# A change to a kernel

A Trainium2 kernel in raw Bass. Each change is traced through the code before it is run; then its result is given, and at the end why.

## The inputs

From the reference program:

~~~python
kernel_name = 'mk_flamingo_gated_d4_seqx_r8_5f686c'
~~~

The reference program's inputs, by name, type and shape:

~~~text
x: float32 [8, 128, 512]
ctx_4096: float32 [8, 128, 512]
mask_BxSxS2_bk0: bool [8, 128, 128]
g_xattn: float32 [4]
g_ffn: float32 [4]
L0_xattn_position_bias: float32 [32, 128, 128]
L0_xattn_ln_weight: float32 [512]
L0_xattn_w_q: float32 [4096, 512]
L0_xattn_w_k: float32 [4096, 512]
L0_xattn_w_v: float32 [4096, 512]
L0_xattn_w_out: float32 [512, 4096]
L0_ffn_W_base: float32 [512, 512]
L0_ffn_b_base: float32 [512]
L0_ffn_W_router: float32 [8, 512]
L0_ffn_A_stack: float32 [8, 16, 512]
L0_ffn_B_stack: float32 [8, 512, 16]
L1_xattn_Wq: float32 [1536, 512]
L1_xattn_Wk: float32 [384, 512]
L1_xattn_Wv: float32 [384, 512]
L1_xattn_Wo: float32 [512, 1536]
L1_ffn_W_base: float32 [512, 512]
L1_ffn_b_base: float32 [512]
L1_ffn_W_gate: float32 [8, 512]
L1_ffn_A: float32 [8, 16, 512]
L1_ffn_B: float32 [8, 512, 16]
L2_xattn_Wq: float32 [512, 512]
L2_xattn_bq: float32 [512]
L2_xattn_Wk: float32 [512, 512]
L2_xattn_bk: float32 [512]
L2_ffn_weight_q: int32 [512, 512]
L2_ffn_scale: float32 [512, 8]
L2_ffn_zp: float32 [512, 8]
L2_ffn_bias: float32 [512]
L3_xattn_Wq: float32 [512, 512]
L3_xattn_bq: float32 [512]
L3_xattn_Wk: float32 [512, 128]
L3_xattn_bk: float32 [128]
L3_xattn_Wv: float32 [512, 128]
L3_xattn_bv: float32 [128]
L3_xattn_Wo: float32 [512, 512]
L3_xattn_bo: float32 [512]
L3_ffn_w_gate: float32 [256, 512]
L3_ffn_s_wgate: float32 [256]
L3_ffn_w_up: float32 [256, 512]
L3_ffn_s_wup: float32 [256]
L3_ffn_w_down: float32 [512, 256]
L3_ffn_s_wdown: float32 [512]
L3_ffn_inv_gate: float32 [512]
L3_ffn_inv_up: float32 [512]
L3_ffn_inv_inter: float32 [256]
~~~

## The kernel

This version passes the check below. Parts that the changes do not touch are left out, as marked.

~~~python
from contextlib import ExitStack
from collections import namedtuple
import concourse.bass as bass
from concourse import mybir
F32 = mybir.dt.float32
F32R = mybir.dt.float32r
BF16 = mybir.dt.bfloat16
U8 = mybir.dt.uint8
U32 = mybir.dt.uint32
I32 = mybir.dt.int32
ALU = mybir.AluOpType
ACT = mybir.ActivationFunctionType
AX_X = mybir.AxisListType.X
P = 128
NB = 8
D = 512
DC = D // P
NPAIR = NB // 2
PT2 = 2 * P
EPS = 1e-5
BIG = 1e30
# ... lines 22 to 29 left out
KV3, G3, HD3 = 8, 4, 16
# ... lines 31 to 34 left out
U3 = 2 * G3
# ... lines 36 to 38 left out
NGROUP = 64
L0F, L1X, L1F, L2X, L2F, L3X, L3F = range(1, 8)
# ... lines 41 to 47 stand in the diff
UNITS_2, COPIES_2 = 2 * STEP_UNITS + V_UNITS, 2 * STEP_COPIES + V_UNITS
UNITS_ALL = UNITS_0 + (NHP - 1) * STEP_UNITS + (NHP // 2 - 1) * V_UNITS
# ... lines 50 to 56 stand in the diff
Step = namedtuple("Step", "p par turn units copies")
def step_at(p):
# ... lines 59 to 62 left out
def steps(eng, body):
    body(step_at(0))
    with eng.Fori(0, NHP // 2 - 2) as it:
        body(Step(2 * it + 1, 1, it + 1, UNITS_0 + STEP_UNITS + UNITS_2 * it, COPIES_0 + STEP_COPIES + COPIES_2 * it))
        body(Step(2 * it + 2, 0, it + 2, UNITS_0 + UNITS_2 + UNITS_2 * it, COPIES_0 + COPIES_2 + COPIES_2 * it))
# ... lines 68 to 73 stand in the diff
        def S(name):
            if name not in sems:
                sems[name] = ctx.enter_context(nc.semaphore(name))
            return sems[name]
        def sb(stack, name, shape, dt=F32):
            return stack.enter_context(nc.sbuf_tensor(name, shape, dt))
        banks2 = [ctx.enter_context(nc.psum_tensor(f"banks{k}", [P, 2, 512], F32)) for k in range(4)]
        def bank(n):
            return banks2[n // 2][:, n % 2, :]
        x_res = sb(ctx, "x_res", [P, NB, D])
        ident = sb(ctx, "ident", [P, P])
        iota8 = sb(ctx, "iota8", [P, NE])
        neg_half = sb(ctx, "neg_half", [P, NB])
        gates = sb(ctx, "gates", [P, 8])
        ln_w = sb(ctx, "ln_w", [P, DC])
        stat = sb(ctx, "stat", [P, NB, 6])
        mv = sb(ctx, "mv", [P, NB, 2])
        ve = sb(ctx, "ve", [P, NB])
        rstd = sb(ctx, "rstd", [P, NB])
        ctx_a = ExitStack()
        ctx_w = ExitStack()
        c_raw = sb(ctx_w, "c_raw", [P, DC, NB * P])
# ... lines 96 to 99 left out
        w_raw, w_part = {}, {}
# ... lines 101 to 121 left out
        diag = sb(ctx_w, "diag", [P, NB, P])
# ... lines 123 to 127 left out
        madd = sb(ctx_a, "madd", [P, NB, P])
        pbias = sb(ctx_a, "pbias", [P, 2, 2, P])
        nmA = sb(ctx_a, "nmA", [P, 2, 4])
        smA = sb(ctx_a, "smA", [P, 2, 4])
        rsA = sb(ctx_a, "rsA", [P, 2, 4])
        mask_raw = sb(ctx_a, "mask_raw", [P, NB, P], U8)
        by_chunk = lambda m: [w[:].rearrange("p (c n) -> p c n", c=DC) for w in w_part[m]]
        by_head = lambda m: [w[:].rearrange("p (h n) -> p h n", h=2) for w in w_part[m]]
        wk_, wv_, wo_, wo_final = by_chunk("k"), by_chunk("v"), by_head("o"), by_head("k")
        wq_ = [w[:].rearrange("p (s c n) -> p s c n", s=7, c=2) for w in w_part["q"]]
# ... lines 138 to 145 stand in the diff
        ffn = {}
        ctx_g = ExitStack()
# ... lines 148 to 185 left out
        cTpp = [sb(ctx_g, "cT_part0", [P, DC, PT2], F32R), cT_lo]
# ... lines 187 to 245 left out
        wk2 = [sb(ctx_p, f"wk2_{l}", [P, DC, D], F32R) for l in range(2)]
# ... lines 247 to 249 left out
        w2q = sb(ctx_p, "w2q", [P, DC, D], I32)
        sc2 = sb(ctx_p, "sc2", [P, DC, D])
        zp2 = sb(ctx_p, "zp2", [P, DC, D])
# ... lines 253 to 287 left out
        x_dram = A["x"].rearrange("b s d -> s b d")
# ... lines 289 to 299 left out
        def pairs_split(eng, body, third, fourth, end):
            with eng.Fori(0, NPAIR - 2) as i:
                body(i, False)
            third()
            body(NPAIR - 2, False)
            fourth()
            body(NPAIR - 1, True)
            end()
        nothing = lambda: None
# ... lines 309 to 312 left out
        def _(sp):
            def load(slot, source):
                sp.dma_start(w_raw[slot][:, 0:source.shape[1]], source).then_inc(S(f"w{slot}_ld"), 16)
# ... lines 316 to 319 left out
            sp.dma_start(w_raw["k"][:, K_PARTS[0]], A["w0k"][0][:, K_PARTS[0]]).then_inc(S("k0_ld"), 16)
# ... lines 321 to 332 stand in the diff
            sp.dma_start(ln_w[:], A["ln_w"]).then_inc(S("g_loaded"), 16)
# ... lines 334 to 336 left out
            sp.wait_ge(S("pj"), K_UNITS)
            load("k", A["w0k"][1])
# ... lines 339 to 342 left out
            def head_pair(s):
# ... lines 344 to 346 left out
                if par == 0:
                    sp.wait_ge(S("pj"), units)
                    if is_step(p, NHP - 2):
                        sp.dma_start(x_raw[:], x_dram).then_inc(S("g_loaded"), 16)
# ... lines 351 to 355 left out
                sp.wait_ge(S("pj"), units + K_UNITS)
# ... lines 357 to 371 left out
            def load_ctx(i):
                sp.dma_start(cTp[:], A["ctxT"][:, :, bass.ds(i * PT2, PT2)]).then_inc(S("cT_ld"), 16)
# ... lines 374 to 396 left out
            sp.dma_start(w2q[:], A["w2q"]).then_inc(S("f2_ld"), 16)
            for c in range(DC):
                for h in range(2):
                    g = 2 * c + h
                    for t, n in ((sc2, "sc2"), (zp2, "zp2")):
                        sp.dma_start(t[h * NGROUP:(h + 1) * NGROUP, c, :],
                                     A[n][g:g + 1, :].to_broadcast([NGROUP, D])).then_inc(S("f2_ld"), 16)
# ... lines 404 to 424 left out
            with sp.Fori(0, NB) as b:
                sp.wait_ge(S("res"), NB * L3F + b + 1)
                sp.dma_start(out_dram[:, b, :], x_res[:, b, :]).then_inc(S("stored"), 16)
            sp.wait_ge(S("stored"), 16 * NB)
        @block.gpsimd
        def _(pool):
            pool.memset(neg_half[:], -0.5)
            pool.memset(ident[:], 0.0)
            pool.iota(iota8[:], pattern=[[1, NE]], base=0, channel_multiplier=0, allow_small_or_imprecise_dtypes=True)
            pool.drain()
            pool.affine_select(out=ident[:], in_=ident[:], compare_op=ALU.not_equal, fill=1.0, base=0,
                               pattern=[[-1, P]], channel_multiplier=1).then_inc(S("const_ready"), 1)
            def split(slot, n):
                pool.wait_ge(S(f"w{slot}_hi"), n + PARTS_0[slot])
                pool.tensor_tensor(w_part[slot][1][:], w_raw[slot][:], w_part[slot][0][:].bitcast(F32),
# ... lines 440 to 446 stand in the diff
                v = V_PARTS[c]
                pool.wait_ge(S("wv_hi"), c + 1)
                pool.tensor_tensor(w_part["v"][1][:, v], w_raw["v"][:, v], w_part["v"][0][:, v].bitcast(F32),
# ... lines 450 to 461 stand in the diff
                if is_step(p, NHP - 1):
                    return
                split("q", p + 1)
                split("o", p)
                split("k", p + 2)
                if par == 0 and not is_step(p, NHP - 2):
                    split("v", turn)
            steps(pool, head_pair)
            def rsqrt(n):
                pool.wait_ge(S("var_ready"), n + 1)
                pool.tensor_tensor(rstd[:, 0:2], ve[:, 0:2], neg_half[:, 0:2], ALU.pow).then_inc(S("rstd_ready"), 1)
            def add_bias(L, i, t, js=(0, 1)):
                for j in js:
                    pool.wait_ge(S("res"), NB * L + 2 * i + j - 1)
                    pool.tensor_tensor(xb[:, j, :], x_res[:, 2 * i + j, :], t[:], ALU.add).then_inc(S("xb_ready"), 1)
# ... lines 477 to 544 left out
            pool.tensor_tensor(kmask2[:], kmask[:, 0], kmask[:, 1], ALU.add).then_inc(S("kmask_ready"), 1)
            pairs_ahead(pool, ffn_pool(L2F, tb["f2"]))
            def f3_rsqrt(n):
                pool.wait_ge(S("f3_var"), n + 1)
                pool.tensor_tensor(rstd[:, 2:4], ve[:, 2:4], neg_half[:, 2:4], ALU.pow).then_inc(S("f3_rstd"), 1)
            def f3_smooth(n, j, w):
                pool.wait_ge(S("f3_xh"), 2 * n + j + 1)
                pool.tensor_tensor(xs[:, j, w, :], xh[:, j, :], inv3[:, w, :], ALU.mult).then_inc(S("f3_xs"), 1)
            pool.wait_ge(S("f3_ld"), 9 * 16)
            pool.wait_ge(S("tb_ready"), 2)
            def x3_divide(U, h):
                k = slice(4 * h, 4 * h + 4)
                pool.wait_ge(S("x3_rs"), 2 * U + h + 1)
                pool.tensor_tensor(p3[:, U % 3, k], p3[:, U % 3, k], rs[:, U % 3, k].unsqueeze(2).to_broadcast([P, 4, P]),
                                   ALU.mult).then_inc(S(f"x3_p{h}"), 1)
# ... lines 560 to 597 left out
        def _(act):
            def context_chunk(c, t=slice(0, NB * P), part=""):
                act.wait_ge(S(f"c{c}{part}_loaded"), 16)
                act.activation(cT[0][:, c, t], c_raw[:, c, t], ACT.Copy).then_inc(S("c_hi"), 1)
            def round_w(slot, n):
                act.wait_ge(S(f"w{slot}_ld"), 16 * (n + 1))
                act.activation(w_part[slot][0][:], w_raw[slot][:], ACT.Copy).then_inc(S(f"w{slot}_hi"), 1)
            def round_part(slot, t):
                act.activation(w_part[slot][0][:, t], w_raw[slot][:, t], ACT.Copy).then_inc(S(f"w{slot}_hi"), 1)
            def store_half(dst, src, done):
                act.wait_ge(S("pj"), done)
                act.activation(dst, src, ACT.Copy).then_inc(S("pj_out"), 1)
            def store_keys(h, half, src, done):
                store_half(kT[:, h, half * HT:(half + 1) * HT], src, done)
            def store_v(b, src, done):
                store_half(vA[:, b, :], src, done)
            def round_q(n):
                act.wait_ge(S("q_sum"), n + 1)
                act.activation(w_part["q"][0][:], w_raw["q"][:], ACT.Copy).then_inc(S("wq_hi"), 1)
            act.wait_ge(S("k0_ld"), 16)
# ... lines 618 to 631 stand in the diff
                t = slice(k * P, (k + 1) * P)
                if k == NPAIR - 1:
                    act.wait_ge(S("xw_ready"), 3 * k + 2)
                    act.activation(xT[0][:, 0:2, :, t], stage[k][:, 0:2], ACT.Copy).then_inc(S("x_prep"), 1)
                    act.wait_ge(S("xw_ready"), 3 * k + 3)
                    act.activation(xT[0][:, 2:, :, t], stage[k][:, 2:], ACT.Copy).then_inc(S("x_prep"), 1)
                    return
# ... lines 639 to 659 stand in the diff
            act.wait_ge(S("x_split"), NPAIR + 1)
            store_half(q_at(0, 1), bank(0), K_UNITS + V_UNITS + 1)
            def exps(p, g):
                act.wait_ge(S("m_ready"), 4 * p + g + 1)
                for t in range(4):
                    e = act.activation(sA[:, g % 2, t, :], sA[:, g % 2, t, :], ACT.Exp, bias=nmA[:, g % 2, t:t + 1],
                                       scale=-1.0, accum_out=smA[:, g % 2, t:t + 1])
                e.then_inc(S("e_done"), 1)
            def store_pT(p, g):
                act.wait_ge(S("tp"), 4 * p + g + 1)
                act.activation(pTA[:, g % 2, :], bank(4), ACT.Copy).then_inc(S("pT_ready"), 1)
            def store_at(p, g):
                act.wait_ge(S("pv"), 4 * p + g + 1)
                act.activation(atT[0][:, g % 2, :], bank(5), ACT.Copy).then_inc(S("at_hi"), 1)
# ... lines 674 to 712 left out
            def store_xnT(L, i, js=(0, 1), banks=(0, 1)):
                for j in js:
                    act.wait_ge(S("tr"), NB * (L - 1) + 2 * i + j + 1)
                    src, t = bank(banks[j]).rearrange("p (c t) -> p c t", c=DC), slice(j * P, (j + 1) * P)
                    if L in WHOLE:
                        act.activation(xnT[:, :, t], src, ACT.Copy).then_inc(S("xnT_ready"), 1)
                    if L in PARTS:
                        act.activation(xnTp[0][:, :, t], src, ACT.Copy).then_inc(S("xnT_hi"), 1)
            def high(part, raw, name):
                act.activation(part[:], raw, ACT.Copy).then_inc(S(name + "_hi"), 1)
# ... lines 723 to 727 left out
            def ffn_act(L):
                second = int(L == L1F)
                def body(i, last):
# ... lines 731 to 734 left out
                    for j in range(2):
                        act.wait_ge(S("ffn_hst"), NB * second + 2 * i + j + 1)
                        act.activation(hsT[:, j, :], bank(2 + j)[:, 256:256 + P], ACT.Copy).then_inc(S("ffn_hsT"), 1)
                    store_next(L, i, last)
                return body
            def x1_act(i, last):
                for c in range(NCH):
# ... lines 742 to 744 left out
                    act.activation(k1[c * BLK:(c + 1) * BLK, G1 - 1].rearrange("p b (s t) -> p b s t", s=2), src[HD1:P],
                                   ACT.Copy).then_inc(S("k1_ready"), 1)
                def queries(kv, c0, c1):
# ... lines 748 to 750 left out
                    for c in range(c0, c1):
                        e = act.activation(q1[c * BLK:(c + 1) * BLK, kv % 2, G1 - 1, :], src[HD1:P, c - c0], ACT.Copy,
                                           scale=float(HD1) ** -0.5)
# ... lines 754 to 870 left out
            def x1_queries(kv):
                k = slice(NCH * P * kv, NCH * P * (kv + 1))
                act.activation(wq1[0][:, :, k], wq1_raw[:, :, k], ACT.Copy).then_inc(S("wq1_hi"), 1)
# ... lines 874 to 892 left out
            act.wait_ge(S("scaled"), 1)
            x2_queries(0)
            x2_context(1)
            def f2_weights():
                act.wait_ge(S("scaled"), 2)
# ... lines 898 to 902 left out
            act.wait_ge(S("scaled"), 3)
            x3_act()
            def round_inner(i):
                act.wait_ge(S("scaled"), (4, 6, 7)[i])
# ... lines 907 to 909 left out
            def round_rows():
                act.wait_ge(S("scaled"), 5)
                for j in range(2):
                    for w in range(2):
                        e = act.activation(qs[:, NPAIR - 1, j, w, :], xs[:, j, w, :], ACT.Copy, bias=ROUND,
                                           scale=rsc[:, j, w:w + 1])
# ... lines 916 to 927 left out
        def _(pe):
# ... lines 929 to 943 left out
            def queries_of(p, m, copies, dst):
                if m == 0:
                    pe.wait_ge(S("wq_lo"), p + 1)
# ... lines 947 to 959 left out
                mm.then_inc(S("pj"), 1)
            for k in range(BUSY):
# ... lines 962 to 972 stand in the diff
                                       stop=c == DC - 1 and n == len(PASSES) - 1)
                    if c == DC - 1:
                        mm.then_inc(S("pj"), 1)
            def turn_x(k):
                for j, b in enumerate((k, k + NPAIR)):
                    if j == 0:
                        pe.wait_ge(S("x_prep"), k + 1)
                    pe.wait_ge(S("xr_ready"), 2 * k + j + 1)
# ... lines 981 to 1011 left out
            def head_pair(s):
# ... lines 1013 to 1033 left out
                def scores(g):
                    half, h = g // 2, g % 2
# ... lines 1036 to 1049 left out
                def attend(g):
                    half, h = g // 2, g % 2
# ... lines 1052 to 1143 left out
            def ffn_pe(L, f):
                w, second = ffn[f], int(L == L1F)
                def body(i, last):
# ... lines 1147 to 1163 left out
                    for j in range(2):
                        pe.wait_ge(S("ffn_hs"), NB * second + 2 * i + j + 1)
                        pe.transpose(bank(2 + j)[:, 256:256 + P], hs[:, j, :], ident[:]).then_inc(S("ffn_hst"), 1)
# ... lines 1167 to 1174 left out
            def x1_pe(i, last):
# ... lines 1176 to 1263 left out
                project(1, 0, 2 * NCH - 1)
                turn_next(L1X, i, last)
# ... lines 1266 to 1280 stand in the diff
            def x2_pe(i, last):
# ... lines 1282 to 1284 left out
                for half in range(2):
                    pe.wait_ge(S("q2_ready"), 2 * i + half + 1)
                    for j in range(2):
                        for c in (2 * half, 2 * half + 1):
                            mm = pe.matmul(bank(6 + j)[:, 0:P], q2[:, c, j * P:(j + 1) * P], k2[:, c, j * P:(j + 1) * P],
                                           start=c == 0, stop=c == DC - 1)
# ... lines 1291 to 1302 stand in the diff
                    pe.matmul(bank(6 + j), pT2[:, j, :], ctk[:, j, :], start=True, stop=True).then_inc(S("x2_out"), 1)
# ... lines 1304 to 1331 left out
            def x3_queries(i, g0, g1, b):
                for g in range(g0, g1):
                    for c in range(DC):
                        mm = pe.matmul(bank(b)[:, (g % 2) * PT2:(g % 2 + 1) * PT2], wq3[:, c, g * P:(g + 1) * P],
                                       xnT[:, c, :], start=c == 0, stop=c == DC - 1)
                    if g % 2 == 1:
                        mm.then_inc(S("q3_mm"), 1)
            def x3_pe():
                def scores(U):
# ... lines 1341 to 1345 left out
                    for half in range(2):
                        rows = slice(half * HALF3, (half + 1) * HALF3)
                        if U > 1:
                            pe.wait_ge(S("x3_e"), 2 * (U - 2) + half + 1)
                        pe.matmul(banks2[2 - U % 2][:, half, :], q3[rows, i % 2, g, j * P:(j + 1) * P], kbd[rows, i % 2, j],
                                  start=True, stop=True).then_inc(S("x3_s"), 1)
                def turn(U):
                    for half in range(2):
                        pe.wait_ge(S(f"x3_p{half}"), U + 1)
# ... lines 1355 to 1357 left out
                def attend(U):
# ... lines 1359 to 1365 left out
                    for half in range(2):
                        pe.wait_ge(S("x3_pT"), 2 * U + half + 1)
# ... lines 1368 to 1393 left out
                def fill_late(i, u):
# ... lines 1395 to 1400 left out
                    if u == 6:
                        x3_project(i, 0, 3, G3)
# ... lines 1403 to 1405 left out
                wait_xnT(L3X, 0, 1)
                x3_keys(0)
# ... lines 1408 to 1416 stand in the diff
                    if u == 7 and i + 2 < NPAIR:
# ... lines 1418 to 1421 left out
                    elif i == NPAIR - 1 and u >= G3:
                        x3_project(i, 0, u - G3, u - G3 + 1)
                    elif i == 0 and u < G3:
                        fill_first(i, u)
                    elif i < NPAIR - 1 and u < G3:
# ... lines 1427 to 1444 left out
            def f3_gate_up(i, j):
                if i > 0:
                    pe.wait_ge(S("f3_g"), 2 * i + j - 1)
                for w in range(2):
                    pe.wait_ge(S("f3_qT"), 4 * i + 2 * j + w + 1)
                    for c in range(DC):
                        for l in range(2):
                            mm = pe.matmul(bank(4 + j)[:, w * I3:(w + 1) * I3], qTs[:, w, c, j * P:(j + 1) * P],
                                           wg3p[l][:, c, w * I3:(w + 1) * I3], start=c == 0 and l == 0,
                                           stop=c == DC - 1 and l == 1)
                mm.then_inc(S("f3_gu"), 1)
# ... lines 1456 to 1473 left out
            ffn_pe(L1F, "f1")
            pe.wait_ge(S("wq2_lo"), 1)
# ... lines 1476 to 1483 stand in the diff
            pe.wait_ge(S("x3_ld"), 7 * 16)
# ... lines 1485 to 1487 left out
            f3_gate_up(0, 0)
            f3_gate_up(0, 1)
            pe.wait_ge(S("res"), NB * L3F)
# ... lines 1491 to 1499 stand in the diff
                f3_turn_inner(NPAIR - 1, j)
                f3_down(NPAIR - 1, j, 2)
                if j == 0:
                    for k in range(BUSY_END):
                        pe.matmul(bank(4)[:, 0:P], ident[:], ident[:], start=True, stop=True)
        @block.vector
        def _(dve):
            dve.sem_inc(S("at_lo"), 1)
            dve.sem_inc(S("o_added"), 2)
            def weight_sums(n):
                w = wq_block
                dve.wait_ge(S("wq_ld"), 16 * (n + 1))
                dve.tensor_tensor(w[:, WS1], w[:, WS3], w[:, W22], ALU.add)
                dve.drain()
                dve.tensor_tensor(w[:, WS3], w[:, W11], w[:, WS3], ALU.subtract)
# ... lines 1515 to 1544 stand in the diff
                for j in range(2):
                    dve.wait_ge(S("xr_used"), 2 * k + j + 1)
                    dve.tensor_tensor(x[:, 2 - 2 * j:4 - 2 * j].rearrange("p s c t -> p (s c) t"),
                                      bank(4 + j).rearrange("p (c t) -> p c t", c=DC),
                                      ln_w[:].unsqueeze(2).to_broadcast([P, DC, P]), ALU.mult).then_inc(S("xw_ready"), 1)
                dve.drain()
                dve.tensor_tensor(x[:, XT1], x[:, XT3], x[:, X11], ALU.subtract)
                dve.drain()
                dve.tensor_tensor(x[:, XT3], x[:, X22], x[:, XT3], ALU.subtract)
                dve.tensor_tensor(x[:, XT2], x[:, X22], x[:, XT1], ALU.subtract)
                dve.drain()
                dve.tensor_tensor(x[:, XT4], x[:, XT2], x[:, X21], ALU.subtract).then_inc(S("xw_ready"), 1)
            def rows_low(k, part=0, s0=0, s1=7):
                t = slice(k * P, (k + 1) * P)
# ... lines 1559 to 1568 stand in the diff
            def query_sum(first, copies, m, n):
                dve.drain()
                dve.wait_ge(S("pj"), first + m + 1)
                if m == 1:
                    dve.wait_ge(S("pj_out"), copies + 1)
                    e = dve.tensor_tensor(q_at(1, 1), q_at(0, 1), bank(n), ALU.add)
                if m == 2:
                    e = dve.tensor_tensor(q_at(0, 1), q_at(0, 1), bank(n), ALU.add)
                if m == 3:
                    e = dve.tensor_tensor(q_at(0, 0), q_at(1, 1), bank(n), ALU.add)
                if m == 4:
                    dve.tensor_tensor(q_at(1, 1), q_at(1, 1), bank(n), ALU.add).then_inc(S("q_out"), 1)
# ... lines 1581 to 1588 left out
            def ln_stats(b0, k=0, done="var_ready", j0=0):
                for j in range(j0, 2):
                    dve.bn_stats(stat[:, k + j, :], x_res[:, b0 + j, :])
                dve.drain()
                for j in range(2):
                    dve.bn_aggr(mv[:, k + j, :], stat[:, k + j, :])
                dve.drain()
                dve.tensor_scalar(ve[:, k:k + 2], mv[:, k:k + 2, 1], EPS, None, ALU.add).then_inc(S(done), 1)
            def ln_apply(n, b0):
# ... lines 1598 to 1600 left out
                for j in range(2):
                    dve.tensor_scalar(xn[:, j, :], x_res[:, b0 + j, :], mv[:, j, 0:1], rstd[:, j:j + 1],
                                      ALU.subtract, ALU.mult).then_inc(S("xn_ready"), 1)
            def head_pair(s):
                p, par, turn, units, copies = s
                first, last, gated = is_step(p, 0), is_step(p, NHP - 1), is_step(p, NHP - 2)
                def scores(g):
                    half, h = g // 2, g % 2
# ... lines 1609 to 1615 left out
                    for t in range(4):
                        e = dve.tensor_tensor_reduce(out=sA[:, h, t, :], in0=sA[:, h, t, :], in1=madd[:, 4 * half + t, :],
                                                     scale=-1.0, scalar=0.1 * BIG, op0=ALU.add, op1=ALU.min,
# ... lines 1619 to 1633 left out
                def add_out(p, b):
                    dve.wait_ge(S("o_done"), NB * p + b + 2)
                    dve.tensor_tensor(x_res[:, b, :], bank(6 + b % 2), x_res[:, b, :], ALU.add).then_inc(S("o_added"), 1)
# ... lines 1637 to 1639 left out
                def add_gated(p, b, n, done):
                    dve.wait_ge(S("o_done"), NB * p + b + 2)
                    dve.scalar_tensor_tensor(out=x_res[:, b, :], in0=bank(n), scalar=gates[:, 0:1],
                                             in1=x_res[:, b, :], op0=ALU.mult, op1=ALU.add).then_inc(S(done), 1)
# ... lines 1644 to 1779 left out
            def x1_dve(i, last):
                def queries_lo(kv, c0, c1):
                    dve.wait_ge(S("q1_ready"), 8 * i + 2 * kv + c0 // 2 + 1)
                    src, scale = bank(6 + c0 // 2).rearrange("p (c t) -> p c t", c=2), float(HD1) ** -0.5
# ... lines 1784 to 1792 left out
                for c in range(NCH):
# ... lines 1794 to 1797 left out
                    dve.tensor_tensor(by_set(k1_lo[G1 - 1][t]), src[HD1:P], by_set(k1[t, G1 - 1].bitcast(F32)),
                                      ALU.subtract).then_inc(S("k1_lo"), 1)
                queries_lo(0, 0, 2)
                queries_lo(0, 2, NCH)
                for s in range(2):
                    for b in range(2):
# ... lines 1804 to 1806 left out
                        dve.tensor_tensor(v1_lo[b][:, s, :], bank(2 + 2 * b + s)[:, 0:KV1 * HD1], v1[:, b, s, :].bitcast(F32),
                                          ALU.subtract).then_inc(S("v1_ready"), 1)
# ... lines 1809 to 1850 left out
            def x2_keys(i):
                for c in range(DC):
                    if c % 2 == 0:
                        dve.wait_ge(S("k2_mm"), 2 * i + c // 2 + 1)
                    dve.tensor_scalar(k2[:, c, :], bank(4 + c // 2)[:, (c % 2) * PT2:(c % 2 + 1) * PT2], bk2[:, c:c + 1], None,
                                      ALU.add).then_inc(S("k2_ready"), 1)
            def x2_dve(i, last):
                for j in range(2):
                    dve.wait_ge(S("x2_s"), 2 * i + j + 1)
                    dve.tensor_reduce(nm[:, j, 0:1], bank(6 + j)[:, 0:P], AX_X, ALU.max, negate=True).then_inc(S("x2_max"), 1)
                for j in range(2):
                    dve.wait_ge(S("x2_e"), 2 * i + j + 1)
                    recip_scale(j, 1)
                    dve.tensor_scalar(p2[:, j, :], p2[:, j, :], rs[:, j, 0:1], None, ALU.mult).then_inc(S("x2_p"), 1)
                next_lo(L2X, i, last)
                if not last:
                    next_stats(i + 1)
                    x2_keys(i + 1)
                    next_apply(L2X, i + 1)
                for j in range(2):
                    dve.wait_ge(S("x2_out"), 2 * i + j + 1)
                    update(i, j, bank(6 + j), 2, x_res[:, 2 * i + j, :])
                if isinstance(i, int) and i == NPAIR - 2:
                    next_stats(0)
# ... lines 1875 to 1884 left out
            def scales(dst, inv, amax):
# ... lines 1886 to 1888 left out
                dve.reciprocal(inv, dst)
                dve.drain()
            def f3_apply(i):
                dve.wait_ge(S("f3_rstd"), i + 1)
                for j in range(2):
                    dve.tensor_scalar(xh[:, j, :], x_res[:, 2 * i + j, :], mv[:, 2 + j, 0:1], rstd[:, 2 + j:3 + j],
                                      ALU.subtract, ALU.mult).then_inc(S("f3_xh"), 1)
            def f3_max(i, j, w):
                dve.wait_ge(S("f3_xs"), 4 * i + 2 * j + w + 1)
# ... lines 1898 to 1905 stand in the diff
                dve.drain()
                for j in js:
                    for w in range(2):
                        dve.tensor_scalar(qs[:, i, j, w, :], qs[:, i, j, w, :], ROUND + QMAX, ROUND - QMAX, ALU.min, ALU.max)\
                           .then_inc(S("f3_q"), 1)
            def x3_dve():
                def keys(i):
                    dve.wait_ge(S("kv3_mm"), 2 * i + 1)
                    for j in range(2):
                        dve.scalar_tensor_tensor(out=kbd[:, i % 2, j], in0=bank(6)[:, j * P:(j + 1) * P].unsqueeze(1)
                                                 .to_broadcast([P, KV3 // 2, P]),
                                                 scalar=bk3[:, 0:1], in1=kmask2[:].unsqueeze(2).to_broadcast([P, KV3 // 2, P]),
                                                 op0=ALU.add, op1=ALU.mult).then_inc(S("kv3_ready"), 1)
                def values(i):
                    dve.wait_ge(S("kv3_mm"), 2 * i + 2)
                    for j in range(2):
                        dve.tensor_tensor(vbd[:, j, :].rearrange("p (h n) -> p h n", n=KV3_ROW)[:, :, 0:HD3],
                                          bank(6 if i else 3)[:, PT2 + j * P:PT2 + (j + 1) * P].rearrange("p (h n) -> p h n", n=HD3),
                                          bv3[:].rearrange("p (h n) -> p h n", n=HD3), ALU.add).then_inc(S("kv3_ready"), 1)
# ... lines 1925 to 1928 left out
                def sums(U, h):
                    dve.wait_ge(S("x3_e"), 2 * U + h + 1)
                    k = slice(4 * h, 4 * h + 4)
                    dve.reciprocal(rs[:, U % 3, k], sm[:, U % 3, k]).then_inc(S("x3_rs"), 1)
                def attended(i, j):
                    dve.wait_ge(S("x3_pv"), U3 * i + G3 * (j + 1))
                    dve.tensor_copy(y3[:, j], bank(6 + j).rearrange("p (g t) -> p g t", g=G3)).then_inc(S("y3_ready"), 1)
# ... lines 1936 to 1961 left out
                def middle_pair(i, u):
# ... lines 1963 to 1965 left out
                        f3_max(i - 2, 1, 1)
# ... lines 1967 to 1979 stand in the diff
                        if i + 2 < NPAIR:
                            next_apply(L3X, i + 1)
                        if i > 1:
                            f3_clip(i - 2, (0,))
# ... lines 1984 to 1986 left out
                    if u == 7:
                        f3_max(i - 1, 0, 1)
                        f3_max(i - 1, 1, 0)
                        if i > 1:
                            f3_clip(i - 2, (1,))
                    if i == 1 and u < 2:
                        split_weights(u + 4)
                def last_pair(u):
# ... lines 1995 to 2010 stand in the diff
                    if u == 6:
                        f3_max(i - 1, 1, 0)
                    if u == 7:
                        f3_max(i - 1, 1, 1)
                        f3_scales(i - 1)
                        f3_round(i - 1)
                keys(0)
                values(0)
                ln_stats(2)
# ... lines 2020 to 2027 left out
                for U, i, u in units3:
# ... lines 2029 to 2043 left out
                        middle_pair(i, u)
                    else:
# ... lines 2046 to 2052 stand in the diff
                    dve.wait_ge(S("f3_e"), 2 * i + j + 1)
                    dve.scalar_tensor_tensor(out=sg[:, j, :], in0=bank(4 + j)[:, 0:I3], scalar=xsc[:, i, j, 0:1],
                                             in1=eg[:, j, :], op0=ALU.mult, op1=ALU.mult)
                dve.drain()
                for j in range(j0, j1):
                    dve.scalar_tensor_tensor(out=sg[:, j, :], in0=bank(4 + j)[:, I3:2 * I3], scalar=xsc[:, i, j, 1:2],
                                             in1=sg[:, j, :], op0=ALU.mult, op1=ALU.mult).then_inc(S("f3_g"), 1)
# ... lines 2060 to 2072 left out
            def f3_quantise(i, j):
                inner_scales(i, j, j + 1)
                dve.tensor_scalar(iq[:, j, :], it_[:, j, :], iri[:, j:j + 1], ROUND, ALU.mult, ALU.add)
                inner_clip(j, j + 1)
            def f3_products(i):
                for j in range(2):
                    dve.wait_ge(S("f3_out"), 2 * i + j + 1)
                    dve.scalar_tensor_tensor(out=x_res[:, 2 * i + j, :], in0=bank((2 if i == NPAIR - 1 else 6) + j),
                                             scalar=isc[:, i, j:j + 1],
                                             in1=x_res[:, 2 * i + j, :], op0=ALU.mult, op1=ALU.add).then_inc(S("res"), 1)
            ffn_dve(L0F, 4, 2.0)
            pairs_ahead(dve, x1_dve)
# ... lines 2085 to 2101 stand in the diff
            dve.wait_ge(S("kmask_ready"), 1)
            dve.tensor_scalar(bq3[:], bq3[:], float(HD3) ** -0.5, None, ALU.mult).then_inc(S("scaled"), 1)
            dve.wait_ge(S("f3_ld"), 9 * 16)
            dve.tensor_scalar(sd3[:], sd3[:], gates[:, 7:8], None, ALU.mult).then_inc(S("f3_ws"), 1)
# ... lines 2106 to 2111 stand in the diff
            dve.drain().then_inc(S("scaled"), 1)
# ... lines 2113 to 2118 stand in the diff
            f3_scales(NPAIR - 1)
            dve.drain().then_inc(S("scaled"), 1)
            f3_swiglu(1)
            inner_scales(1)
            dve.drain().then_inc(S("scaled"), 1)
# ... lines 2124 to 2126 left out
            f3_clip(NPAIR - 1)
            f3_swiglu(2)
            inner_scales(2)
            dve.drain().then_inc(S("scaled"), 1)
# ... lines 2131 to 2138 left out
def kernel(**inputs):
# ... lines 2140 to 2142 left out
    I = {k: np.asarray(v) for k, v in inputs.items()}
    def chunks(w):
# ... lines 2145 to 2158 left out
    halves = [2 * h + o for o in range(2) for h in range(KV3 // 2)]
# ... lines 2160 to 2199 left out
~~~

## The check

Each version is built for the chip and then run in the instruction-level simulator with its race detector on. The run must end, and the outputs must be finite and agree with the reference within bounds. A version can fail by a data race, a semaphore race, a deadlock, NaN or inf, wrong values, a read of memory that it has not written, or a refusal by the build. The simulator fills memory that was never written with NaN and refuses most reads of bytes that still belong to an earlier tile.

## Change 1, to the kernel above

~~~diff
--- before.py
+++ after.py
@@ -41,7 +41,7 @@
 WHOLE = {L0F: 0, L1F: 1, L3X: 2}
 PARTS = {L1X: 0, L1F: 1, L2X: 2, L2F: 3}
 BUSY = 13
-BUSY_END = 12
+BUSY_END = 6
 Q_UNITS, K_UNITS, V_UNITS = 7, 4, NB
 STEP_UNITS, STEP_COPIES = K_UNITS + Q_UNITS, K_UNITS + 1
 UNITS_0, COPIES_0 = STEP_UNITS + V_UNITS, STEP_COPIES + V_UNITS
@@ -50,7 +50,7 @@
 HT = NB * P // 2
 W11, W12, W22, WS3, WS1, WS2, WS4 = range(7)
 X11, X21, XT3, X22, XT1, XT2, XT4 = range(7)
-K_PARTS = (slice(0, 2 * P), slice(2 * P, DC * 2 * P))
+K_PARTS = (slice(0, 2 * P), slice(2 * P, 4 * P), slice(4 * P, DC * 2 * P))
 V_PARTS = [slice(c * 4 * P, (c + 1) * 4 * P) for c in range(DC)]
 PARTS_0 = {"k": len(K_PARTS), "v": DC, "q": 1, "o": 1}
 PRODUCTS = ((W11, X11), (WS2, XT2), (W12, X21), (WS1, XT1), (WS3, XT3), (WS4, X22), (W22, XT4))
@@ -68,6 +68,8 @@
     for p in range(NHP - 3, NHP):
         body(step_at(p))
 PASSES = ((0, 0), (0, 1), (1, 0))
+C_PARTS = [(c, slice(h * HT, (h + 1) * HT)) for c in range(2) for h in range(2)] + [(c, slice(0, NB * P)) for c in (2, 3)]
+X_ORDER = [b for k in range(NPAIR) for b in (k, k + NPAIR)]
 def build(nc, A, out):
     with ExitStack() as ctx:
         sems = {}
@@ -138,8 +140,8 @@
         wq_block = w_raw["q"][:].rearrange("p (s n) -> p s n", s=7)
         q_at = lambda h, half: qT[:, h, half * HT:(half + 1) * HT]
         rv = sb(ctx_a, "rv", [P, NB])
-        ms = sb(ctx_a, "ms", [P, NB])
-        rr = sb(ctx_a, "rr", [P, NB])
+        xvar = sb(ctx_a, "xvar", [P, 2, NB])
+        xrs = sb(ctx_a, "xrs", [P, 2, NB])
         ctx_a.close()
         ctx_b = ExitStack()
         ctx_f = ExitStack()
@@ -321,12 +323,15 @@
             for half in range(2):
                 t = slice(half * HT, (half + 1) * HT)
                 sp.dma_start(c_raw[:, 0, t], A["ctxT"][:, 0, t]).then_inc(S(f"c0{'ab'[half]}_loaded"), 16)
-            sp.dma_start(w_raw["k"][:, K_PARTS[1]], A["w0k"][0][:, K_PARTS[1]]).then_inc(S("wk_ld"), 16)
-            for c in range(1, DC):
+            sp.dma_start(c_raw[:, 1, :], A["ctxT"][:, 1, :]).then_inc(S("c1_loaded"), 16)
+            k_rest = slice(K_PARTS[1].start, K_PARTS[2].stop)
+            sp.dma_start(w_raw["k"][:, k_rest], A["w0k"][0][:, k_rest]).then_inc(S("wk_ld"), 16)
+            for c in range(2, DC):
                 sp.dma_start(c_raw[:, c, :], A["ctxT"][:, c, :]).then_inc(S(f"c{c}_loaded"), 16)
-            for k in range(2):
-                sp.dma_start(x_res[:, 4 * k:4 * k + 4, :], x_dram[:, 4 * k:4 * k + 4, :]).then_inc(S(f"x{k}_loaded"), 16)
             load("v", A["w0v"][0])
+            for n in range(2):
+                for b in (2 * n, NPAIR + 2 * n):
+                    sp.dma_start(x_res[:, b:b + 2, :], x_dram[:, b:b + 2, :]).then_inc(S(f"x{n}_loaded"), 16)
             load("q", A["w0q"][0])
             for k, g in enumerate(("g_xattn", "g_ffn")):
                 sp.dma_start(gates[:, 4 * k:4 * k + 4], row(A[g])).then_inc(S("g_loaded"), 16)
@@ -440,7 +445,7 @@
                                    ALU.subtract).then_inc(S(f"w{slot}_lo"), 1)
             for c in range(DC):
                 t = slice(c * 2 * P, (c + 1) * 2 * P)
-                pool.wait_ge(S("wk_hi"), 2 if c else 1)
+                pool.wait_ge(S("wk_hi"), min(c, 2) + 1)
                 pool.tensor_tensor(w_part["k"][1][:, t], w_raw["k"][:, t], w_part["k"][0][:, t].bitcast(F32),
                                    ALU.subtract).then_inc(S("wk_lo"), 1)
             def first_values(c):
@@ -450,12 +455,11 @@
                                    ALU.subtract).then_inc(S("wv_lo"), 1)
             for c in range(DC):
                 first_values(c)
-            pool.wait_ge(S("a_var"), 1)
-            pool.tensor_tensor(rstd[:], ve[:], neg_half[:], ALU.pow).then_inc(S("a_rstd"), 1)
-            pool.wait_ge(S("a_var"), 2)
-            pool.tensor_tensor(rr[:], ms[:], neg_half[:], ALU.pow).then_inc(S("a_rstd"), 1)
-            pool.wait_ge(S("xr_ready"), NB)
-            split("q", 0)
+            for n in range(2):
+                t = slice(n * NPAIR, (n + 1) * NPAIR)
+                pool.wait_ge(S("a_var"), n + 1)
+                pool.tensor_tensor(xrs[:, :, t], xvar[:, :, t], neg_half[:, 0:NPAIR].unsqueeze(1).to_broadcast([P, 2, NPAIR]),
+                                   ALU.pow).then_inc(S("a_rstd"), 1)
             split("k", 1)
             def head_pair(s):
                 p, par, turn, _, _ = s
@@ -618,14 +622,17 @@
             round_part("k", K_PARTS[0])
             for half in range(2):
                 context_chunk(0, slice(half * HT, (half + 1) * HT), "ab"[half])
+            for c, t in C_PARTS[2:4]:
+                context_chunk(c, t)
             act.wait_ge(S("wk_ld"), 16)
             round_part("k", K_PARTS[1])
-            for c in range(1, DC):
-                context_chunk(c)
+            round_part("k", K_PARTS[2])
+            for c, t in C_PARTS[4:]:
+                context_chunk(c, t)
             act.wait_ge(S("wv_ld"), 16)
             for v in V_PARTS:
                 round_part("v", v)
-            act.wait_ge(S("c_lo"), DC + 1)
+            act.wait_ge(S("c_lo"), len(C_PARTS))
             for u in range(K_UNITS):
                 store_keys(u // 2, u % 2, bank(u), u + 1)
             def rows_high(k):
@@ -639,21 +646,23 @@
                 act.wait_ge(S("xw_ready"), 3 * k + 3)
                 act.activation(xT[0][:, :, :, t], stage[k][:], ACT.Copy).then_inc(S("x_prep"), 1)
             def diagonal(k):
-                for b in (k, k + NPAIR):
-                    e = act.activation(diag[:, b, :], ident[:], ACT.Copy, scale=rr[:, b:b + 1])
+                for j, b in enumerate((k, k + NPAIR)):
+                    e = act.activation(diag[:, b, :], ident[:], ACT.Copy, scale=xrs[:, 1, 2 * k + j:2 * k + j + 1])
                 e.then_inc(S("x_prep"), 1)
+            store_v(0, bank(0), K_UNITS + 1)
             act.wait_ge(S("const_ready"), 1)
-            act.wait_ge(S("a_rstd"), 2)
-            diagonal(0)
-            store_v(0, bank(0), K_UNITS + 1)
-            for k in range(1, NPAIR):
+            for k in range(NPAIR):
+                if k % 2 == 0:
+                    act.wait_ge(S("a_rstd"), k // 2 + 1)
                 diagonal(k)
-            store_v(1, bank(1), K_UNITS + 2)
-            round_q(0)
+                if k == 1:
+                    store_v(1, bank(1), K_UNITS + 2)
             for b in range(2, NB):
                 store_v(b, bank(b % 2), K_UNITS + b + 1)
                 if b < 2 + NPAIR:
                     rows_high(b - 2)
+                if b == 2:
+                    round_q(0)
             act.wait_ge(S("g_loaded"), 64)
             act.activation(gates[:], gates[:], ACT.Tanh).then_inc(S("gates_ready"), 1)
             round_w("k", 1)
@@ -962,11 +971,11 @@
                 pe.matmul(bank(7)[:, 0:P], ident[:], ident[:], start=True, stop=True)
             for c in range(DC):
                 pe.wait_ge(S("wk_lo"), c + 1)
-                pe.wait_ge(S("c_lo"), c + 2 if c else 1)
-                for n, u in enumerate((0, 2, 1, 3) if c == 0 else range(4)):
+                pe.wait_ge(S("c_lo"), 2 * c + 1 if c < 2 else c + 3)
+                for n, u in enumerate((0, 2, 1, 3) if c < 2 else range(4)):
                     h, half = u // 2, u % 2
-                    if c == 0 and n == 2:
-                        pe.wait_ge(S("c_lo"), 2)
+                    if c < 2 and n == 2:
+                        pe.wait_ge(S("c_lo"), 2 * c + 2)
                     for n, (l, r) in enumerate(PASSES):
                         mm = pe.matmul(bank(u), wk_[l][:, c, h * P:(h + 1) * P],
                                        cT[r][:, c, half * 512:(half + 1) * 512], start=c == 0 and n == 0,
@@ -1266,15 +1275,15 @@
                 project(1, 2 * NCH - 1, NCH * (KV1 - 1))
                 pe.wait_ge(S("x1_at1"), 4 * i + 4)
                 project(1, NCH * (KV1 - 1), NCH * KV1)
-            def x2_product(w, t, b0, done, halves=(0, 1)):
-                for oc in range(DC // 2 * halves[0], DC // 2 * (halves[-1] + 1)):
+            def x2_product(w, t, b0, done, chunks=range(DC)):
+                for oc in chunks:
                     mm = split_product(bank(b0 + oc // 2)[:, (oc % 2) * PT2:(oc % 2 + 1) * PT2],
                                        lambda l, c: w[l][:, c, oc * P:(oc + 1) * P], lambda r, c: t[r][:, c, :])
                     if oc % 2 == 1:
                         mm.then_inc(S(done), 1)
-            def x2_keys(i, half):
+            def x2_keys(i, chunks):
                 pe.wait_ge(S("cT_lo"), NPAIR + i + 1)
-                x2_product(wk2, cTpp, 4, "k2_mm", (half,))
+                x2_product(wk2, cTpp, 4, "k2_mm", chunks)
             def x2_queries(i):
                 wait_parts(L2X, i, 1)
                 x2_product(wq2, xnTp, 2, "q2_mm")
@@ -1291,12 +1300,12 @@
                         if half == 1:
                             mm.then_inc(S("x2_s"), 1)
                 if not last:
-                    x2_keys(i + 1, 0)
+                    x2_keys(i + 1, range(DC - 1))
                 for j in range(2):
                     pe.wait_ge(S("x2_p"), 2 * i + j + 1)
                     pe.transpose(bank(2 + j)[:, 0:P], p2[:, j, :], ident[:]).then_inc(S("x2_tp"), 1)
                 if not last:
-                    x2_keys(i + 1, 1)
+                    x2_keys(i + 1, (DC - 1,))
                 pe.wait_ge(S("ctk_ld"), 16 * (i + 1))
                 for j in range(2):
                     pe.wait_ge(S("x2_pT"), 2 * i + j + 1)
@@ -1408,9 +1417,10 @@
                 x3_values(0)
                 x3_queries(0, 0, 2, 7)
                 pe.wait_ge(S("kv3_ready"), 4)
+                x3_queries(0, 2, 3, 6)
                 scores(0)
                 scores(1)
-                x3_queries(0, 2, G3, 6)
+                x3_queries(0, 3, G3, 6)
                 for U, i, u in units3:
                     if U + 2 < UNITS_3:
                         scores(U + 2)
@@ -1476,8 +1486,7 @@
             x2_queries(0)
             pe.wait_ge(S("wk2_lo"), 1)
             pe.wait_ge(S("res"), NB * L2X)
-            x2_keys(0, 0)
-            x2_keys(0, 1)
+            x2_keys(0, range(DC))
             pairs_ahead(pe, x2_pe)
             pe.wait_ge(S("wf_lo"), 2)
             pairs_ahead(pe, f2_pe)
@@ -1491,9 +1500,12 @@
             for i in range(NPAIR - 1):
                 f3_turn(i + 1)
                 f3_gate_up(i + 1, 0)
+                if i == 0:
+                    f3_gate_up(i + 1, 1)
                 f3_turn_inner(i, 0)
                 f3_turn_inner(i, 1)
-                f3_gate_up(i + 1, 1)
+                if i > 0:
+                    f3_gate_up(i + 1, 1)
                 f3_down(i, 0)
                 f3_down(i, 1)
             for j in range(2):
@@ -1515,30 +1527,38 @@
                 dve.tensor_tensor(w[:, WS2], w[:, WS1], w[:, W11], ALU.subtract)
                 dve.drain()
                 dve.tensor_tensor(w[:, WS4], w[:, W12], w[:, WS2], ALU.subtract).then_inc(S("q_sum"), 1)
-            for n, (c, t) in enumerate([(0, slice(0, HT)), (0, slice(HT, NB * P))] + [(c, slice(0, NB * P)) for c in range(1, DC)]):
+            for n, (c, t) in enumerate(C_PARTS):
                 dve.wait_ge(S("c_hi"), n + 1)
                 dve.tensor_tensor(cT[1][:, c, t], c_raw[:, c, t], cT[0][:, c, t].bitcast(F32),
                                   ALU.subtract).then_inc(S("c_lo"), 1)
-            for b in range(NB):
-                if b % 4 == 0:
-                    dve.wait_ge(S(f"x{b // 4}_loaded"), 16)
-                dve.bn_stats(stat[:, b, :], x_res[:, b, :])
-            dve.drain()
-            for b in range(NB):
-                dve.bn_aggr(mv[:, b, :], stat[:, b, :])
-            dve.drain()
-            dve.tensor_scalar(ve[:], mv[:, :, 1], EPS, None, ALU.add).then_inc(S("a_var"), 1)
-            dve.drain()
-            dve.reciprocal(rv[:], ve[:])
-            dve.drain()
-            dve.tensor_tensor(ms[:], mv[:, :, 1], rv[:], ALU.mult)
-            dve.drain()
-            dve.tensor_scalar(ms[:], ms[:], EPS, None, ALU.add).then_inc(S("a_var"), 1)
-            dve.wait_ge(S("a_rstd"), 1)
-            for b in (b for k in range(NPAIR) for b in (k, k + NPAIR)):
-                dve.tensor_scalar(x_res[:, b, :], x_res[:, b, :], mv[:, b, 0:1], rstd[:, b:b + 1], ALU.subtract,
-                                  ALU.mult).then_inc(S("xr_ready"), 1)
-            weight_sums(0)
+            def x_stats(n):
+                dve.wait_ge(S(f"x{n}_loaded"), 32)
+                for k in range(n * NPAIR, (n + 1) * NPAIR):
+                    dve.bn_stats(stat[:, k, :], x_res[:, X_ORDER[k], :])
+            def x_scales(n):
+                t = slice(n * NPAIR, (n + 1) * NPAIR)
+                dve.drain()
+                for k in range(n * NPAIR, (n + 1) * NPAIR):
+                    dve.bn_aggr(mv[:, k, :], stat[:, k, :])
+                dve.drain()
+                dve.tensor_scalar(xvar[:, 0, t], mv[:, t, 1], EPS, None, ALU.add)
+                dve.drain()
+                dve.reciprocal(rv[:, t], xvar[:, 0, t])
+                dve.drain()
+                dve.tensor_tensor(xvar[:, 1, t], mv[:, t, 1], rv[:, t], ALU.mult)
+                dve.drain()
+                dve.tensor_scalar(xvar[:, 1, t], xvar[:, 1, t], EPS, None, ALU.add).then_inc(S("a_var"), 1)
+            def x_apply(n):
+                dve.wait_ge(S("a_rstd"), n + 1)
+                for k in range(n * NPAIR, (n + 1) * NPAIR):
+                    b = X_ORDER[k]
+                    dve.tensor_scalar(x_res[:, b, :], x_res[:, b, :], mv[:, k, 0:1], xrs[:, 0, k:k + 1], ALU.subtract,
+                                      ALU.mult).then_inc(S("xr_ready"), 1)
+            x_stats(0)
+            x_scales(0)
+            x_stats(1)
+            x_apply(0)
+            x_scales(1)
             dve.wait_ge(S("g_loaded"), 64)
             def rows_sums(k):
                 x = stage[k]
@@ -1559,10 +1579,18 @@
                 dve.wait_ge(S("x_prep"), NPAIR + k + part + 1)
                 dve.tensor_tensor(xT[1][:, s0:s1, :, t], stage[k][:, s0:s1], xT[0][:, s0:s1, :, t].bitcast(F32),
                                   ALU.subtract).then_inc(S("x_split"), 1)
-            for k in range(NPAIR):
-                rows_sums(k)
-                if k >= 1:
-                    rows_low(k - 1)
+            rows_sums(0)
+            x_apply(1)
+            weight_sums(0)
+            rows_sums(1)
+            rows_low(0)
+            dve.wait_ge(S("wq_hi"), 1)
+            dve.tensor_tensor(w_part["q"][1][:], w_raw["q"][:], w_part["q"][0][:].bitcast(F32),
+                              ALU.subtract).then_inc(S("wq_lo"), 1)
+            rows_sums(2)
+            rows_low(1)
+            rows_sums(3)
+            rows_low(2)
             rows_low(NPAIR - 1, 0, 0, 2)
             rows_low(NPAIR - 1, 1, 2, 7)
             dve.tensor_scalar(madd[:], mask_raw[:], -1.0, BIG, ALU.add, ALU.mult)
@@ -1898,8 +1926,8 @@
                 dve.tensor_reduce(am[:, j, w:w + 1], xs[:, j, w, :], AX_X, ALU.max, apply_absolute_value=True)
             def f3_scales(i):
                 scales(xsc[:, i], rsc[:], am[:])
-            def f3_round(i):
-                for j in range(2):
+            def f3_round(i, js=(0, 1)):
+                for j in js:
                     for w in range(2):
                         dve.tensor_scalar(qs[:, i, j, w, :], xs[:, j, w, :], rsc[:, j, w:w + 1], ROUND, ALU.mult, ALU.add)
             def f3_clip(i, js=(0, 1)):
@@ -1967,13 +1995,13 @@
                     if u == 1:
                         dve.drain()
                         ln_stats(2 * i - 2, 2, "f3_var")
+                    if u == 2 and i + 2 < NPAIR:
+                        ln_stats(2 * i + 4)
                     if u == 2 and i > 1:
                         f3_scales(i - 2)
                         f3_round(i - 2)
                     if u == 3:
                         f3_apply(i - 1)
-                        if i + 2 < NPAIR:
-                            ln_stats(2 * i + 4)
                     if u == 4:
                         keys(i + 1)
                     if u == 5:
@@ -1995,16 +2023,15 @@
                     i = NPAIR - 1
                     if u == 0:
                         f3_max(i - 2, 1, 1)
+                        f3_scales(i - 2)
                     if u == 1:
                         updated(i - 1, 1)
-                        f3_scales(i - 2)
+                        f3_round(i - 2, (0,))
                     if u == 2:
                         ln_stats(2 * i - 2, 2, "f3_var")
-                        f3_round(i - 2)
                     if u == 3:
+                        f3_round(i - 2, (1,))
                         f3_apply(i - 1)
-                    if u == 4:
-                        f3_clip(i - 2)
                     if u == 5:
                         f3_max(i - 1, 0, 0)
                         f3_max(i - 1, 0, 1)
@@ -2046,7 +2073,7 @@
                         last_pair(u)
                 attended(NPAIR - 1, 1)
                 updated(NPAIR - 1, 0)
-                f3_clip(NPAIR - 2)
+                f3_clip(NPAIR - 3)
                 updated(NPAIR - 1, 1)
             def f3_swiglu(i, j0=0, j1=2):
                 for j in range(j0, j1):
@@ -2085,17 +2112,24 @@
             ffn_dve(L1F, 5, 1.0)
             dve.wait_ge(S("wkq2_ld"), 64)
             dve.tensor_scalar(bq2[:], bq2[:], float(D) ** -0.5, None, ALU.mult).then_inc(S("scaled"), 1)
-            dve.wait_ge(S("f2_ld"), 16 * (1 + 4 * DC))
-            for c in range(DC):
-                dve.tensor_tensor(zp2[:, c, :], w2q[:, c, :], zp2[:, c, :], ALU.subtract)
-            dve.drain()
-            for c in range(DC):
-                dve.tensor_tensor(zp2[:, c, :], zp2[:, c, :], sc2[:, c, :], ALU.mult)
-            dve.drain().then_inc(S("scaled"), 1)
+            def f2_offsets():
+                dve.wait_ge(S("f2_ld"), 16 * (1 + 4 * DC))
+                for c in range(DC):
+                    dve.tensor_tensor(zp2[:, c, :], w2q[:, c, :], zp2[:, c, :], ALU.subtract)
+            def f2_scales():
+                dve.drain()
+                for c in range(DC):
+                    dve.tensor_tensor(zp2[:, c, :], zp2[:, c, :], sc2[:, c, :], ALU.mult)
+                dve.drain().then_inc(S("scaled"), 1)
             next_stats(0)
             next_apply(L2X, 0)
             x2_keys(0)
-            pairs_split(dve, x2_dve, nothing, nothing, nothing)
+            x2_dve(0, False)
+            f2_offsets()
+            x2_dve(1, False)
+            f2_scales()
+            x2_dve(2, False)
+            x2_dve(3, True)
             pairs_split(dve, f2_dve, nothing, nothing, nothing)
             dve.wait_ge(S("x3_ld"), 7 * 16)
             dve.tensor_scalar(tb["x3"][:], tb["x3"][:], gates[:, 3:4], None, ALU.mult).then_inc(S("tb_ready"), 1)
@@ -2106,6 +2140,7 @@
             x3_dve()
             dve.drain()
             ln_stats(NB - 2, 2, "f3_var")
+            f3_clip(NPAIR - 2, (0,))
             f3_apply(NPAIR - 1)
             f3_swiglu(0)
             inner_scales(0)
@@ -2113,6 +2148,7 @@
             f3_max(NPAIR - 1, 0, 0)
             dve.wait_ge(S("f3_rd"), 1)
             inner_clip()
+            f3_clip(NPAIR - 2, (1,))
             f3_max(NPAIR - 1, 0, 1)
             f3_max(NPAIR - 1, 1, 0)
             f3_max(NPAIR - 1, 1, 1)
~~~

### Trace

1. Hunks in order.
   - BUSY_END goes 12 to 6 and K_PARTS gets three slices. C_PARTS and X_ORDER are new.
   - `ms`, `rr` are replaced by `xvar`, `xrs` [P,2,NB].
   - SP load order changes, with two DMAs per `x{n}_loaded`.
   - Pool: new `wk_hi` waits, two `xrs` powers, `split("q", 0)` and the `xr_ready` wait dropped.
   - ACT: context and key rounding order, `c_lo` wait, diagonals, `store_v`, `round_q` moved.
   - PE: `c_lo` waits; x2 keys by chunk, banks 4 and 5; x3 query g=2 before scores, bank 6; f3_gate_up(1, 1) before the inner turns.
   - DVE: statistics in halves, the `wq_lo` subtraction, f3_round in halves, f3_clip moves, ln_stats at u 2, x2 unrolled around f2_offsets and f2_scales.

2. Key weights. Parts are columns 0:256, 256:512, 512:1024; the second DMA covers 256:1024. ACT makes `wk_hi` 1, 2, 3. Pool waits `min(c, 2) + 1` = 1, 2, 3, 3, and chunks 2 and 3 lie in part 2. PARTS_0["k"] becomes 3, so split("k", 1) waits 4, which round_w("k", 1) gives. Counts agree.

3. Context. ACT produces c0a, c0b, c1a, c1b, c2, c3 as `c_hi` 1 to 6; context_chunk(1, ...) waits `c1_loaded` for both halves. DVE walks the same list. PE waits 1 then 2 at c=0, 3 then 4 at c=1, 5 at c=2, 6 at c=3. At n==2 the unit is u=1, the first with half 1. The inner `n` shadows the outer one only after the test. ACT's wait for all six closes the set.

4. Are the x rows loaded before bn_stats? n=0 loads blocks 0,1 and 4,5; X_ORDER[0:4] is 0,4,1,5. n=1 loads 2,3,6,7 and reads 2,6,3,7. The wait is 32, the full total of the two DMAs, so the partial-count hazard of the Trainium skill's DMA page does not arise.

5. Scales. x_scales has a drain between each dependent pair: stat to mv, mv to xvar 0, to rv, to xvar 1, then `a_var`. Pool waits n+1 and computes [P,2,4] with `neg_half[:, 0:NPAIR]` broadcast, SBUF only, and neg_half is Pool's own earlier memset followed by a drain. x_apply(n) waits `a_rstd` n+1 and reads mv k and xrs[0, k]. The diagonal reads xrs[1, 2k+j] for block k or k+4, which is X_ORDER[2k+j]. Indices match. Both powers follow first_values and need nothing from PE, so `a_rstd` 2 always arrives: x_scales(1) precedes every PE wait of DVE.

6. Can the ACT, PE and DVE order lock? ACT now does store_v(0), diagonals 0 and 1, store_v(1), diagonals 2 and 3, store_v(2), rows_high(0), round_q(0).
   - DVE rows_sums(0) needs PE turn_x(0), which needs `x_prep` 1 and `xr_ready` 2. x_apply(0) gives four.
   - store_v(0) before diagonal(0) is dangerous only if PE turns x before value unit 0. That PE order is in lines left out. Values were ready earlier than the diagonals in the old code too, so value first is natural, but this is not shown.
   - round_q(0) waits `q_sum`, from weight_sums(0), after rows_sums(0) and x_apply(1). rows_high(0) already needed rows_sums(0). No cycle.
   - DVE rows_low(0) waits `x_prep` 5 from rows_high(0), then `wq_hi` 1 from round_q(0), the next ACT item. ACT then goes to store_v(3), and rows_high(1) finds rows_sums(1) issued before both waits.
   - rows_sums(2) then needs turn_x(2), whose `xr_ready` 6 comes from x_apply(1), already done.

7. Is `wq_lo` now a semaphore race, with DVE and Pool both incrementing? DVE increments first; PE's queries of p=0 wait 1. Pool's split("q", 1) waits `wq_hi` 2, behind round_q(1), `q_sum` 2 and a reload of w_raw["q"], which must follow PE's use. The increments are chained. The DVE subtraction reads w_raw after its own weight_sums with `q_sum` and `wq_hi` between, so the read sees finished data.
   The dropped `xr_ready` wait on Pool guarded no operand of split("k", 1), which has its own `wk_hi` wait. `x_split` still reaches 5.

8. x2 keys. PE range(3) writes bank 4 (oc 0, 1, increment) and bank 5 low half (oc 2), then transposes into banks 2 and 3, then oc 3 in bank 5 with the second increment. Could oc 2 overwrite bank 5 while DVE still reads it for pair i? Scores use every k2 chunk of pair i, and k2 chunks 2, 3 are DVE's reads of bank 5; the score chain ends before x2_keys(i+1). The exact `k2_ready` wait is left out, but scores without it would be stale. DVE reads bank 5 for i+1 only at `k2_mm` 2(i+1)+2, after oc 3. oc 3's start clears bits, not the finished data of oc 2.

9. DVE x2 unrolled. Bodies 0, 1, 2 False and 3 True are the same sequence as pairs_split, and the `isinstance` test fires only at 2. f2_offsets waits `f2_ld`, and f2_scales begins with a drain. `scaled` 2 now comes after x2_dve(1). f2_weights on ACT waits 2; its call site is left out. As a callback at the third slot of pairs_split it comes after ACT's body 1, which is all DVE needs. A call before the loop would lock; `def` as a callback speaks against that.

10. x3 start. `kv3_ready` 4 frees bank 6 (keys) and bank 3 (values). Query g=2 writes bank 6 low, scores use banks 4, 5 and 2, 3, then g=3 writes bank 6 high and increments. `q3_mm` count is the same.

11. DVE f3. Middle: ln_stats at u 2 uses slots 0:2, last read by an earlier apply, while the f3 statistics use 2:4; next_apply is still at u 5. Last pair: f3_scales(1) follows f3_max(1,1,1) at once, as at u 7 where f3_scales(2) follows its f3_max; the opening of `scales` is left out. f3_round(1, 0) at u 1, f3_round(1, 1) at u 3 before f3_apply(2), so Pool cannot have replaced xs. rsc is rewritten only at u 7.

12. Clips run pair 1, pair 2 j 0, pair 2 j 1, pair 3, so `f3_q` keeps its order. PE turns pair 1 after `res` NB*L3F, and clip 1 precedes updated(3, 1). Turn of pair 2 comes in loop trip i=1; clip (2, 1) waits for `f3_rd` 1, from ACT's round_inner(0) after `scaled` 4, given earlier by DVE. No cycle.

13. f3_gate_up(1, 1) before the inner turns waits `f3_g` 2 (swiglu(0), done) and `f3_qT` 8 from f3_turn(1), issued earlier. Bank 5 is free through `f3_g`. A lock would need the qT copies of j=1 to stand behind inner copies; those lines are left out.

14. Weighing: every printed count, bank and drain agrees. Space grows by 64 bytes in a stack closed at once. The riskiest new access is oc 2 into bank 5, closed by the score chain on k2. What remains is hidden order: PE values against turn_x(0), f2_weights' place, the f3 copies. The forecast is a pass, with deadlock as the main alternative.

Verdict before the run: it passes the check (chance of passing: 80 in 100).

### Result

The version passed the check. It also gave the right result on a Trainium2 chip.

## Why change 1 passed

A near version failed with a data race:

~~~text
PsumBankConflict: PSUM bank conflict (core 0): PE WRITE(banks3) and the earlier DVE READ(banks3) both use PSUM bank 6, partitions 0-31, and nothing orders them: the earlier instruction is DVE instruction #2291 and engine PE is only synchronized with DVE instructions through #2286.
[cut]
~~~

From that version to this one:

~~~diff
--- before.py
+++ after.py
@@ -1417,6 +1417,6 @@
                 x3_values(0)
                 x3_queries(0, 0, 2, 7)
+                pe.wait_ge(S("kv3_ready"), 4)
                 x3_queries(0, 2, 3, 6)
-                pe.wait_ge(S("kv3_ready"), 4)
                 scores(0)
                 scores(1)
~~~

The break was easiest at the start of `x3_pe`. The change moves `x3_queries(0, 2, 3, 6)` ahead of `scores(0)`. That call writes `bank(6)[:, 0:PT2]`, and DVE's `keys(0)` reads `bank(6)[:, j * P:(j + 1) * P]` for both j, the same 256 columns. Each of those two reads increments `kv3_ready`; `values(0)` adds two more after reading bank 3. So `pe.wait_ge(S("kv3_ready"), 4)`, placed before the moved call, puts PE's write after both bank 6 reads have completed.

The near version differs only in having that wait after the call. Its message names `PE WRITE(banks3)` against `DVE READ(banks3)` in bank 6, with PE synchronized only through DVE #2286 while the read is #2291. `banks3` holds banks 6 and 7, so the reader is likely one of the two `scalar_tensor_tensor` reads in `keys(0)`.

In the passing kernel before the change, all bank 6 queries after the keys stood behind this wait and the first two scores.

The deciding rule is in the message: nothing may leave two engines' accesses to one bank and quadrant unordered. The Trainium skill's PSUM page agrees, per bank and quadrant. The near version on a chip: not run.

The trace in hindsight. The forecast was right. Step 10 decided it: `kv3_ready` 4 frees bank 6 and bank 3 before query g=2. It did not spell out the four increments, and step 14 named the bank 5 write of oc 2 as the riskiest access, while the near run shows the bank 6 write depends on one line. 

Step 6 guessed that values precede `turn_x(0)`; steps 8, 9, 11 and 13 leaned on left-out lines: the `k2_ready` wait, the call of `f2_weights`, the opening of `scales` and the qT copies. The pass settles that none of these deadlocks or races in the simulator; the chip run gave the right result.

To carry over. When a matmul that writes a PSUM bank is moved earlier on PE, find the last read of that bank by another engine and check that the wait covering that read's increment still stands before the moved write.
